# A change to a kernel

A Trainium2 kernel in raw Bass. Each change is traced through the code before it is run; then its result is given, and at the end why.

## The inputs

From the reference program:

~~~python
kernel_name = 'mk_gnn_preln_d1_gnn_r64_b75b6d'
_drawn_inputs = setup_inputs
def setup_inputs(seed: int=0):
    np.random.seed(seed)
    _w = jnp.asarray
    def _rec_inputs():
        import jax
        import jax.numpy as jnp
        _gk = jax.random.key(seed)
        x = -0.000202 + 1 * jax.random.normal(jax.random.fold_in(_gk, 1), (100000, 128), jnp.float32)
        src = jax.random.randint(jax.random.fold_in(_gk, 2), (50000,), 0, 100000, jnp.int32)
        dst = jax.random.randint(jax.random.fold_in(_gk, 3), (50000,), 0, 100000, jnp.int32)
        _o = jnp.argsort(dst, stable=True)
        src = src[_o]
        dst = dst[_o]
        edge_type_4 = jax.random.randint(jax.random.fold_in(_gk, 12), (50000,), 0, 4, jnp.int32)
        return (x, src, dst, edge_type_4)
    x, src, dst, edge_type_4 = _rec_inputs()
    def _L0_gnn_setup():
        import jax, jax.numpy as jnp
        import numpy as np
        N_NODES = 50000
        N_EDGES = 10000
        HIDDEN = 128
        EDGE_TYPES = 4
        key = jax.random.key(seed)
        ks = jax.random.split(key, 12)
        H, T = (HIDDEN, EDGE_TYPES)
        s1 = 1.0 / np.sqrt(2 * H)
        s2 = 1.0 / np.sqrt(H)
        return {'x': jax.random.normal(ks[0], (N_NODES, H), dtype=jnp.float32), 'edge_index': jax.random.randint(ks[1], (2, N_EDGES), 0, N_NODES, dtype=jnp.int64), 'edge_type': jax.random.randint(ks[2], (N_EDGES,), 0, T, dtype=jnp.int64), 'W1': jax.random.uniform(ks[3], (T, 2 * H, H), jnp.float32, -s1, s1), 'b1': jax.random.uniform(ks[4], (T, H), jnp.float32, -s1, s1), 'W2': jax.random.uniform(ks[5], (T, H, H), jnp.float32, -s2, s2), 'b2': jax.random.uniform(ks[6], (T, H), jnp.float32, -s2, s2), 'W_ih': jax.random.uniform(ks[7], (3 * H, H), jnp.float32, -s2, s2), 'W_hh': jax.random.uniform(ks[8], (3 * H, H), jnp.float32, -s2, s2), 'b_ih': jax.random.uniform(ks[9], (3 * H,), jnp.float32, -s2, s2), 'b_hh': jax.random.uniform(ks[10], (3 * H,), jnp.float32, -s2, s2)}
    _L0_gnn_all = _L0_gnn_setup()
    _L0_gnn_in = {k: v for k, v in _L0_gnn_all.items() if k in ('W1', 'b1', 'W2', 'b2', 'W_ih', 'W_hh', 'b_ih', 'b_hh')}
    del _L0_gnn_all
    return {'x': x, 'src': src, 'dst': dst, 'edge_type_4': edge_type_4, 'L0_gnn_W1': _L0_gnn_in['W1'], 'L0_gnn_b1': _L0_gnn_in['b1'], 'L0_gnn_W2': _L0_gnn_in['W2'], 'L0_gnn_b2': _L0_gnn_in['b2'], 'L0_gnn_W_ih': _L0_gnn_in['W_ih'], 'L0_gnn_W_hh': _L0_gnn_in['W_hh'], 'L0_gnn_b_ih': _L0_gnn_in['b_ih'], 'L0_gnn_b_hh': _L0_gnn_in['b_hh']}
def setup_inputs(seed=0):
    import zlib
    import numpy as np
    out = dict(_drawn_inputs(seed))
    spreads = {}
    factors = {'L0_gnn_b1': 27.024, 'L0_gnn_b2': 6.062, 'L0_gnn_b_hh': 4.909, 'L0_gnn_b_ih': 2.683}
    for name, (base, spread) in spreads.items():
        noise = np.random.default_rng([zlib.crc32(name.encode()), seed]).standard_normal(out[name].shape)
        drawn = base * np.exp(spread * noise) if base else spread * noise
        out[name] = jnp.asarray(drawn.astype(out[name].dtype))
    for name, factor in factors.items():
        out[name] = (out[name] * factor).astype(out[name].dtype)
    return out
~~~

## The kernel

This version passes the check below. Parts that the changes do not touch are left out, as marked.

~~~python
from contextlib import ExitStack
import concourse.bass as bass
from concourse import mybir
F32 = mybir.dt.float32
F32R = mybir.dt.float32r
I32 = mybir.dt.int32
ALU = mybir.AluOpType
ACT = mybir.ActivationFunctionType
AX_X = mybir.AxisListType.X
P = 128
D = 128
TYPES = 4
TILES = 4
GROUP = TILES * P
HALF = GROUP // 2
WIN = 64
EPS = 1e-5
RSQRT_SEED = 0x5F3759DF
CAP_TILES = 102
CAP = CAP_TILES * P
UNITS = 2 * CAP_TILES
PITCH = 272
ROW = 2 * D + 1
TAG = 2 * D
UNROLL = 8
HEAD = 64
LAG = 20
AHEAD = 7
MARGIN = 5
PIECES = (32, 16, 8)
LONGEST = PIECES[0]
VALUE_BITS = 17
KEY_ONE = 1 << 29
PICK_OPS = 22
SPAN = (1 << 12) - 1
WRITE_FROM = 16
WRITE_EVERY = 4
WRITE_HEAD = 112
LIST_HEAD = 128
LN_COLS = 32
LN_ROOTS = 12
def groups_of(rows):
    return -(-rows // GROUP)
def due(value):
    return not isinstance(value, int) or value > 0
def within(g, count):
    return not isinstance(g, int) or 0 <= g < count
def uses(g, slot, ring, inc):
    return (g - slot) * (inc // ring) + inc
def pipeline(nc, eng, last, loop_end, step, head=HEAD):
    for i in range(0, head):
        step(i, i % UNROLL)
    with nc.Fori(head, loop_end - UNROLL + 1, UNROLL, engines=[eng.engine], hint_back_edge=True) as i:
        for j in range(UNROLL):
            step(i + j, j)
    for i in range(loop_end, last + 1):
        step(i, i % UNROLL)
def gnn_layer(nc, x, edge_rows, dst_cols, dst_flat, types, W1, b1, W2, b2, WihT, WhhT, b_ih, b_hh, out):
    NODES = x.shape[0]
    NG = groups_of(NODES)
    EG = edge_rows.shape[1]
    ECOLS = EG * TILES
    EROWS = ECOLS * P
    SEGMENTS = -(-ECOLS // P)
    BOUNDS = 2 * NG
    BP = BOUNDS // 4
    LAST = NG - 1 + LAG + 2
    LOOP_END = (UNITS - 2) // UNROLL * UNROLL
    JUNK = TYPES * CAP
    WRITES = SEGMENTS * TYPES * 2 * len(PIECES)
    lists = nc.dram_tensor("lists", (JUNK + WRITES * P * LONGEST, 2), I32, kind="Internal").ap()
    DENSE = TYPES * CAP
    MROWS = DENSE + NG * GROUP
    messages = nc.dram_tensor("messages", (MROWS, PITCH), F32, kind="Internal").ap()
    node_sums = nc.dram_tensor("node_sums", (NG * GROUP + P, D), F32, kind="Internal").ap()
    starts_dram = nc.dram_tensor("starts", (P * 16,), I32, kind="Internal").ap()
    ctx = ExitStack()
    with ctx:
        def sb(name, shape, dt=F32):
            return ctx.enter_context(nc.sbuf_tensor(name, shape, dt))
        def sem(name):
            return ctx.enter_context(nc.semaphore(name))
# ... lines 83 to 112 left out
        picks = sb("picks", [P, (SEGMENTS - 1) * TYPES, 2, 2 * LONGEST], I32)
        rows_now = sb("rows_now", [P, UNROLL, 2, 2], I32)
        bound_i = sb("bound_i", [P, 4], I32)
        bound = sb("bound", [P, 4])
# ... lines 117 to 139 left out
        e_r = sb("e_r", [P, 2, 2 * P])
        e_msg = sb("e_msg", [P, UNROLL, 2, 260], F32R)
        bn = sb("bn", [P, 2, LN_COLS, 3])
        half_var = sb("half_var", [P, LN_COLS])
# ... lines 144 to 167 left out
        def borrow(buffer, at, width):
            return buffer.rearrange("p r w -> p (r w)")[:, at:at + width]
# ... lines 170 to 184 left out
        b2_two, b2_hi, b2_lo, b2_parts = (
            e_msg[:].rearrange("p r t w -> p (r t w)")[:, at * TYPES * D:(at + 1) * TYPES * D] for at in range(4))
        b2_two, b2_parts = b2_two.bitcast(F32), b2_parts.bitcast(F32)
        ends = n_d[:].rearrange("p r w -> p (r w)").bitcast(I32).rearrange("p (k e c) -> p k e c", k=SEGMENTS, e=2)
# ... lines 189 to 195 left out
        key_level = borrow(n_h[:], 7 * P, P).bitcast(I32)
        early = e_msg[:].rearrange("p r t w -> p (r t w)")[:, UNROLL // 2 * 520:].bitcast(F32)
        picks_0 = early[:, 0:4 * P].bitcast(I32).rearrange("p (t s w) -> p t s w", t=TYPES, s=2)
        real, kind_rows = early[:, 6 * P:7 * P], early[:, 7 * P:8 * P]
# ... lines 200 to 202 left out
        ROW_COLS = 2 * len(PIECES) * TYPES
# ... lines 204 to 239 left out
        bank = [ctx.enter_context(nc.psum_tensor(f"bank{b}", [P, GROUP], F32)) for b in range(8)]
# ... lines 241 to 305 left out
        e_gathered = [sem(f"e_gathered{s}") for s in range(UNROLL)]
        e_stored = [sem(f"e_stored{s}") for s in range(UNROLL)]
        ln_vared = sem("ln_vared")
        ln_seeded = sem("ln_seeded")
        ln_ops = sem("ln_ops")
        ln_rooted = sem("ln_rooted")
        ln_shifted = sem("ln_shifted")
        n_stats = sem("n_stats")
        e_tagged = sem("e_tagged")
        e_normed = sem("e_normed")
        e_turned = sem("e_turned")
# ... lines 317 to 348 left out
        N_WEIGHTS = 8
        N_SPLITS = 3
        NODE_TILES = NG * TILES
        LN_LAST = max(UNITS, NG - 1 + LAG - 8)
        LN_END = LN_LAST
        GENERAL_STEP = 16
        CHECK_STEP = 14
        block = ctx.enter_context(nc.Block())
        TAIL = NODES - (NG - 1) * GROUP
        parts = [(k, min(P, TAIL - k * P)) for k in range(TILES) if TAIL > k * P]
        def unit_rows(table, q, pair_):
            two = table[2 * pair_ * CAP:2 * (pair_ + 1) * CAP, :].rearrange("(t c) w -> c t w", t=2)
            return two[bass.ds((q - pair_) * (P // 2), P), :, :]
        def segment_of(q):
            return min(SEGMENTS - 1, -(-(q // 2 + 1 + MARGIN) // (P // TILES)) - 1)
        seg_rows = [min(P, ECOLS - k * P) for k in range(SEGMENTS)]
        @block.sync
        def _(sp):
            def load_segment(k):
                rows = slice(0, seg_rows[k])
                flat = slice(k * P * P, k * P * P + seg_rows[k] * P)
                sp.dma_start(type_rows[rows, k, :], types[0, flat].rearrange("(c p) -> c p", p=P)).then_inc(s_rows[k], 16)
                sp.dma_start(ends[rows, k, 1, :], dst_flat[flat].rearrange("(c p) -> c p", p=P)).then_inc(s_rows[k], 16)
# ... lines 372 to 383 left out
            sp.dma_start(bhh[:], b_hh).then_inc(s_weights, 16)
            sp.dma_start(b1_cols[:], b1.rearrange("t p -> p t"), allow_slow_non_contiguous=True).then_inc(s_weights, 16)
            sp.dma_start(b2_two[:], b2.rearrange("(a t) o -> a (t o)", a=1).to_broadcast([P, TYPES * D])
                         ).then_inc(s_weights, 16)
            def load_rows(q, m):
                s = m % UNROLL
                sp.dma_start(rows_now[:, s], unit_rows(lists, q, m % 2)).then_inc(l_loaded[s], 16)
            def wait_listed(k, pair_):
                sp.wait_ge(l_listed[k][pair_], 2 * len(PIECES) * 16)
            for q in range(2):
                wait_listed(0, q)
                load_rows(q, q)
            for n in range(2):
                sp.dma_start(pairs[:, n, :], dst_flat[n:n + EROWS].rearrange("(p c) -> p c", p=P)
                             ).then_inc(s_pairs, 16)
            def starts_and_general(i):
                if i == 7:
                    sp.wait_ge(s_starts_i, 1)
                    sp.dma_start(starts_dram.rearrange("(p c) -> p c", p=P), starts_i[:]).then_inc(s_starts_out, 16)
                    sp.wait_ge(s_starts_out, 16)
                    for n in range(2):
                        sp.dma_start(starts_two[:, n, :], starts_dram[4 * n:4 * n + 16 * BP]
                                     .rearrange("(p c) -> p c", p=BP)).then_inc(s_starts_two, 16)
                    sp.dma_start(starts[:], starts_dram[0:4 * BOUNDS].rearrange("(a n) -> a n", a=1)
                                 ).then_inc(s_starts, 16)
                if i == GENERAL_STEP:
                    sp.wait_ge(s_general, 1)
                    with sp.If(sp.value_load(general[:], min_val=0, max_val=1) > 0):
                        for k in range(SEGMENTS):
                            sp.dma_start(type_rows[0:seg_rows[k], k, :],
                                         types[0, k * P * P:k * P * P + seg_rows[k] * P].rearrange("(c p) -> c p", p=P)
                                         ).then_inc(g_typed, 16)
                        sp.wait_ge(g_blank, 1)
                        with sp.Fori(0, NODE_TILES) as n:
                            sp.dma_start(node_sums[bass.ds(n * P, P), :], g_zero).then_inc(g_cleared, 16)
                        sp.dma_start(node_sums[NG * GROUP:NG * GROUP + P, :], g_zero).then_inc(g_cleared, 16)
                        sp.wait_ge(g_scattered, 16 * ECOLS)
                        sp.dma_start(g_row_in, node_sums[0:P, :]).then_inc(g_loaded, 16)
                        with sp.Fori(0, NODE_TILES) as n:
                            sp.wait_ge(g_split, n + 1)
                            sp.dma_start(messages[bass.ds(n * P + DENSE, P), 0:ROW],
                                         g_row_out[:, 0:ROW]).then_inc(g_stored, 16)
                            sp.wait_ge(g_stored, 16 * n + 16)
                            sp.dma_start(g_row_in, node_sums[bass.ds(n * P + P, P), :]).then_inc(g_loaded, 16)
                        sp.wait_ge(g_starts, 1)
                    sp.wait_ge(s_starts, 16)
            def step(i, m):
                q, s = i + 2, (m + 2) % UNROLL
                if within(q, UNITS):
                    if isinstance(i, int):
                        if segment_of(q) > segment_of(q - 2):
                            wait_listed(segment_of(q), q % 2)
                        if due(q - 7):
                            sp.wait_ge(e_tagged, q - 7)
                    load_rows(q, m + 2)
                if isinstance(i, int) and i == LIST_HEAD - 1:
                    for k in range(segment_of(q) + 1, SEGMENTS):
                        for pair_ in range(2):
                            wait_listed(k, pair_)
                if isinstance(i, int):
                    starts_and_general(i)
                g, s = i - LAG + 2, (m - LAG + 2) % 4
                if within(g, NG):
                    firsts = nc.values_load_multi_w_load_instructions(
                        starts[0:1, bass.ds(8 * g, 8)], engines=[mybir.EngineType.SP],
                        min_val=0, max_val=MROWS - WIN, skip_runtime_bounds_check_because=
                        "check_inputs flags any start past its list's last window, and general_sums replaces them all")[1]
                    if isinstance(g, int):
                        for q in range(0 if g == 0 else min(g + AHEAD, UNITS), min(g + AHEAD + 1, UNITS)):
                            sp.wait_ge(e_stored[q % UNROLL], uses(q, q % UNROLL, UNROLL, 16))
                    else:
                        q, qs = g + AHEAD, (m - LAG + 2 + AHEAD) % UNROLL
                        sp.wait_ge(e_stored[qs], uses(q, qs, UNROLL, 16))
                    if isinstance(g, int) and due(g - 3):
                        sp.wait_ge(n_summed, g - 3)
                    for half in range(2):
                        for t in range(TYPES):
                            at = t % 2 * WIN
                            if half == 1 and t == 3 and within(g + LAG - 6, UNITS):
                                sp.wait_ge(e_tagged, g + LAG - 6)
                            sp.dma_start(n_win[at:at + WIN, s, 2 * half + t // 2, 0:ROW].bitcast(F32),
                                         messages[bass.ds(firsts[4 * half + t], WIN), 0:ROW]
                                         ).then_inc(n_windowed[s], 16)
            pipeline(nc, sp, LAST, LOOP_END, step, LIST_HEAD)
            for s in range(4):
                last = (NG - 1 - s) // 4 * 4 + s
                extra = 16 * (len(parts) - 1) if last == NG - 1 else 0
                sp.wait_ge(n_stored[s], uses(last, s, 4, 16) + extra)
        @block.gpsimd
        def _(pool):
            G = nc.gpsimd
            G.iota(iota_i[:], pattern=[[1, HALF]], base=0, channel_multiplier=0)
            G.iota(part_i[:], pattern=[[0, 1]], base=0, channel_multiplier=1)
            G.iota(spread_rows.rearrange("p (a n k) -> p a n k", a=3, k=2), pattern=[[0, 3], [1, TYPES * CAP // P // 3], [0, 2]],
                   base=0, channel_multiplier=0).then_inc(s_spread, 1)
            G.iota(spare_i[:, 0:SEGMENTS * ROW_COLS], pattern=[[P * LONGEST, SEGMENTS * ROW_COLS]], base=JUNK,
                   channel_multiplier=LONGEST)
            G.iota(list_base_i, pattern=[[CAP, TYPES]], base=0, channel_multiplier=0)
            G.iota(base_i[:], pattern=[[HALF, 2 * NG]], base=0, channel_multiplier=0)
            G.iota(bound_i[:], pattern=[[HALF, 4]], base=0, channel_multiplier=4 * HALF)
            G.iota(limit_i[:], pattern=[[0, 16]], base=(AHEAD + 1) // 2 * P, channel_multiplier=P)
            G.iota(bound_line_i, pattern=[[HALF, 4 * P]], base=0, channel_multiplier=0)
            G.memset(three_halves[:], 1.5)
            G.memset(g_power[:], -0.5).then_inc(s_iota, 1)
            def write_half(h):
                job, side = h // 2, h % 2
                k, t = job // TYPES, job % TYPES
                rows = slice(0, seg_rows[k])
                source = (picks_0[rows, t, side, :] if k == 0 else picks[rows, job - TYPES, side, :])
                for z, size in enumerate(PIECES):
                    at = 2 * (LONGEST - size) if side else 0
                    written = l_listed[k][t // 2] if side else l_left[job % 2]
                    G.indirect_dma_start(lists, bass.IndirectOffsetOnAxis(ap=list_rows[rows, k, z, side, t:t + 1], axis=0),
                                         source[:, at:at + 2 * size], None).then_inc(written, 16)
            def wait_half(h):
                job, side = h // 2, h % 2
                pool.wait_ge(s_pick, PICK_OPS * (job + 1))
                pool.wait_ge(s_rowed, 1 if job < TYPES else SEGMENTS)
                if side:
                    pool.wait_ge(l_left[job % 2], (job // 2 + 1) * len(PIECES) * 16)
            def gather(q, m, ends_):
                s = m % UNROLL
                for end in ends_:
                    for t in range(2):
                        G.indirect_dma_start(e_x[:, s, 2 * end + t, :], None, x,
                                             bass.IndirectOffsetOnAxis(ap=rows_now[:, s, t, end:end + 1], axis=0)
                                             ).then_inc(e_gathered[s], 16)
            def transfers_may_start(turn):
                pool.wait_ge(l_gated, turn)
                G.tensor_tensor(gate_word[:, 0:1], g_power[0:1, 0:1], g_power[0:1, 0:1], ALU.add).then_inc(l_gated, 1)
            def general_sums():
                pool.wait_ge(s_general, 1)
                with pool.If(pool.value_load(general[:], min_val=0, max_val=1) > 0):
                    pool.wait_ge(g_cleared, 16 * (NODE_TILES + 1))
                    G.tensor_tensor(gate_word[:, 1:2], g_power[0:1, 0:1], g_power[0:1, 0:1], ALU.add).then_inc(g_gated, 1)
                    with pool.Fori(0, ECOLS) as c:
                        pool.wait_ge(g_indexed, c + 1)
                        pool.wait_ge(g_gated, 3 * c + 1)
                        G.tensor_tensor(gate_word[:, 1:2], g_power[0:1, 0:1], g_power[0:1, 0:1], ALU.add).then_inc(g_gated, 1)
                        for end in range(2):
                            G.indirect_dma_start(g_x[:, end, :], None, x,
                                                 bass.IndirectOffsetOnAxis(ap=g_idx[:, end:end + 1], axis=0)
                                                 ).then_inc(g_xed, 16)
                        G.indirect_dma_start(g_sum, None, node_sums,
                                             bass.IndirectOffsetOnAxis(ap=g_idx[:, 2:3], axis=0)).then_inc(g_fetched, 16)
                        pool.wait_ge(g_vared, c + 1)
                        G.tensor_tensor(g_rstd[:], g_var[:], g_power[:], ALU.pow).then_inc(g_rooted, 1)
                        pool.wait_ge(g_summed, c + 1)
                        pool.wait_ge(g_gated, 3 * c + 2)
                        G.tensor_tensor(gate_word[:, 1:2], g_power[0:1, 0:1], g_power[0:1, 0:1], ALU.add).then_inc(g_gated, 1)
                        G.indirect_dma_start(node_sums, bass.IndirectOffsetOnAxis(ap=g_idx[:, 2:3], axis=0),
                                             g_sum, None).then_inc(g_scattered, 16)
                        pool.wait_ge(g_scattered, 16 * c + 16)
                        pool.wait_ge(g_gated, 3 * c + 3)
                        G.tensor_tensor(gate_word[:, 1:2], g_power[0:1, 0:1], g_power[0:1, 0:1], ALU.add).then_inc(g_gated, 1)
            pool.wait_ge(s_iota, 1)
            G.tensor_tensor(gate_word[:, 0:1], g_power[0:1, 0:1], g_power[0:1, 0:1], ALU.add).then_inc(l_gated, 1)
            pool.wait_ge(s_padded, 16)
            for h in range(2 * TYPES):
                wait_half(h)
                transfers_may_start(h + 1)
                write_half(h)
            def relative_tags(g, m):
                s = m % 4
                if not within(g, NG):
                    return
                if isinstance(g, int) and g == 0:
                    pool.wait_ge(s_bases, 1)
                pool.wait_ge(n_windowed[s], uses(g, s, 4, 128))
                if due(g - 1):
                    pool.wait_ge(n_seled, g - 1)
                G.tensor_tensor(n_rel[:, s % 2, :].rearrange("p (h k) -> p h k", h=2),
                                n_win[:, s, :, TAG].bitcast(F32).rearrange("p (h k) -> p h k", h=2),
                                base[:, bass.ds(2 * g, 2)].unsqueeze(2).to_broadcast([P, 2, 2]), ALU.add).then_inc(n_reled, 1)
            def inverse_roots(i, m):
                first = i - 5
                if m % 4 != 1 or not within(first, LN_END):
                    return
                slot = (m - 5) % UNROLL // 4
                made = [0]
                def linked(ins, count=1):
                    made[0] += count
                    ins.then_inc(ln_ops, count)
                    pool.wait_ge(ln_ops, first * (LN_ROOTS // 4) + made[0])
                pool.wait_ge(ln_seeded, first + 4)
                for old, new in ((root, root2), (root2, root), (root, None)):
                    linked(G.tensor_tensor(root_t[:], old[:], old[:], ALU.mult))
                    linked(G.tensor_tensor(root_u[:], root_t[:], half_var[:], ALU.mult))
                    linked(G.tensor_tensor(root_t[:], three_halves[:], root_u[:], ALU.subtract), 1 if new is not None else 2)
                    if new is not None:
                        linked(G.tensor_tensor(new[:], root_t[:], old[:], ALU.mult))
                if due(first - 4):
                    pool.wait_ge(e_normed, first - 4)
                if due(first - LAG + 5):
                    pool.wait_ge(n_normed, first - LAG + 5)
                G.tensor_tensor(rstd[:, slot, :], root_t[:], root[:], ALU.mult).then_inc(ln_rooted, 4)
            def half_of(i):
                if not isinstance(i, int) or i < WRITE_FROM or (i - WRITE_FROM) % WRITE_EVERY:
                    return None
                h = 2 * TYPES + (i - WRITE_FROM) // WRITE_EVERY
                return h if h < 2 * TYPES * SEGMENTS else None
            def step(i, m):
                h = half_of(i)
                if within(i, UNITS):
                    pool.wait_ge(l_loaded[m % UNROLL], uses(i, m % UNROLL, UNROLL, 16))
                    if due(i - 7):
                        pool.wait_ge(e_normed, i - 7)
                if h is not None:
                    wait_half(h)
                transfers_may_start(i + 1 + 2 * TYPES)
                if within(i, UNITS):
                    gather(i, m, (0,))
                relative_tags(i - LAG + 1, m - LAG + 1)
                if within(i, UNITS):
                    gather(i, m, (1,))
                if h is not None:
                    write_half(h)
                inverse_roots(i, m)
                if isinstance(i, int) and i == 3:
                    pool.wait_ge(s_rank_i, 1)
                    for b in range(4):
                        for k, table in enumerate((dst_flat[0:EROWS], types[0, :])):
                            G.indirect_dma_start(found[:, k, b, :], None, table.rearrange("(c p) -> c p", p=P),
                                                 bass.IndirectOffsetOnAxis(ap=rank_i[:, b:b + 1], axis=0)
                                                 ).then_inc(s_found, 16)
                if isinstance(i, int) and i == GENERAL_STEP:
                    general_sums()
            pipeline(nc, pool, LAST, LOOP_END, step, WRITE_HEAD)
        @block.vector
        def _(dve):
            V = nc.vector
            chain = [0]
            def link(ins):
                chain[0] += 1
                ins.then_inc(s_prep, 1)
                dve.wait_ge(s_prep, chain[0])
            def begin():
                V.memset(counted[:], 0.0)
                V.memset(first_f[:], 0.0)
                V.memset(last_f[:], 0.0)
                V.memset(turn_mask[:], 0)
                V.memset(odd[:], 0.0)
                V.memset(bn[:], 0.0)
                V.memset(ones128[:], 1.0)
                dve.wait_ge(s_iota, 1)
                link(V.tensor_copy(part[:], part_i[:]))
                link(V.tensor_copy(iota[:], iota_i[:]))
                V.tensor_scalar(above_r[:], iota[:, 0:P], part[:], None, ALU.is_gt)
                V.tensor_copy(ones_r[:], ones128[:])
                V.tensor_scalar(value_mask[:], part_i[:], 0.0, float((1 << VALUE_BITS) - 1), ALU.mult, ALU.add)
                V.tensor_scalar(level_mask[:], part_i[:], 0.0, float(SPAN << VALUE_BITS), ALU.mult, ALU.add)
                V.tensor_copy(spare_rows, spare_rows_i)
                V.tensor_copy(list_base, list_base_i)
                link(V.tensor_scalar(ident[:], iota[:, 0:P], part[:], None, ALU.is_equal))
                V.tensor_tensor(turn_mask[:, 1:2], value_mask[:], level_mask[:], ALU.bitwise_or)
            def count_segment(k):
                rows = slice(0, seg_rows[k])
                dve.wait_ge(s_rows[k], 32)
                link(V.tensor_scalar(real[rows, :], ends[rows, k, 1, :], float(NODES), None, ALU.is_lt))
                link(V.scalar_tensor_tensor(out=kind_rows[rows, :], in0=type_rows[rows, k, :], scalar=1.0,
                                            in1=real[rows, :], op0=ALU.add, op1=ALU.mult))
                for t in range(TYPES):
                    ins = V.tensor_scalar(masks[rows, k, t, :], kind_rows[rows, :], float(t + 1), None, ALU.is_equal)
                link(ins)
                V.memset(counted[rows, k, TYPES:], 1.0)
                link(V.tensor_reduce(counted[rows, k, 0:TYPES], masks[rows, k, :, :].bitcast(F32), AX_X, ALU.add))
                V.tensor_copy(counted_r[:, k, :], counted[:, k, :]).then_inc(s_counted, 1)
            def turn_sources():
                dve.wait_ge(s_edges, 16)
                V.tensor_copy(src_f.rearrange("p (g j) -> p g j", j=TILES), edge_cols[:, :, 0:TILES]).then_inc(s_src, 1)
# ... lines 654 to 694 left out
                def after(n):
                    dve.wait_ge(s_pick, PICK_OPS * job + n)
# ... lines 697 to 730 left out
            def keep_records():
                dve.wait_ge(s_dst, 16)
                V.tensor_copy(dst_f[:], dst_i[:])
                for k in range(2):
                    V.tensor_copy(records[:, :, k:k + 1].rearrange("p (g j) a -> p g (j a)", j=TILES),
                                  edge_cols[:, :, k * TILES:(k + 1) * TILES])
# ... lines 737 to 766 left out
            def rank_bounds():
                V.tensor_copy(bound[:], bound_i[:])
                link(V.tensor_copy(bound_line, bound_line_i))
                for k in range(SEGMENTS):
                    rows = slice(0, seg_rows[k])
                    ins = V.tensor_scalar(passed[rows, k, :], bound_line[rows, :], last_f[rows, k:k + 1], None, ALU.is_gt)
                ins.then_inc(s_passed, 1)
                dve.wait_ge(s_ranked, 1)
                link(V.tensor_copy(ranked[:], bank[3][:, 0:4 * (TYPES + 1)].rearrange("p (b t) -> p b t", b=4)))
                V.tensor_scalar(rank_i[:], ranked[:, :, TYPES], float(ECOLS - 1), None, ALU.min).then_inc(s_rank_i, 1)
            def list_totals():
                link(V.tensor_copy(listed[:], bank[3][:, 64:64 + SEGMENTS * TYPES].rearrange("p (k t) -> p k t", k=SEGMENTS)))
                for k in range(1, SEGMENTS):
                    link(V.tensor_tensor(listed[:, k, :], listed[:, k, :], listed[:, k - 1, :], ALU.add))
            def find_starts():
                dve.wait_ge(s_found, 16 * 8)
                link(V.tensor_copy(found_f, found))
                link(V.tensor_tensor(smaller, found_f[:, 0], bound[:].unsqueeze(2).to_broadcast([P, 4, P]), ALU.is_lt))
                for t in range(TYPES):
                    link(V.scalar_tensor_tensor(out=mine, in0=found_f[:, 1], scalar=float(t), in1=smaller,
                                                op0=ALU.is_equal, op1=ALU.mult))
                    link(V.tensor_reduce(count[:, :, t:t + 1].rearrange("p b a -> p (b a)"), mine, AX_X, ALU.add))
                    link(V.scalar_tensor_tensor(out=starts_f[:, :, t], in0=ranked[:, :, t], scalar=float(t * CAP),
                                                in1=count[:, :, t], op0=ALU.add, op1=ALU.add))
                V.tensor_copy(starts_i[:], starts_f[:].rearrange("p b t -> p (b t)")).then_inc(s_starts_i, 1)
# ... lines 792 to 830 left out
            def general_sums():
                dve.wait_ge(s_general, 1)
                with dve.If(dve.value_load(general[:], min_val=0, max_val=1) > 0):
# ... lines 834 to 885 left out
                    with dve.Fori(0, NODE_TILES) as n:
                        dve.wait_ge(g_loaded, 16 * n + 16)
                        V.tensor_copy(g_row_out[:, 0:D].bitcast(F32R), g_row_in)
                        V.tensor_copy(g_row_out[:, TAG:ROW], g_tag[:]).then_inc(g_blank, 1)
                        dve.wait_ge(g_blank, 2 * n + 3)
                        V.tensor_scalar(g_tag[:], g_tag[:], float(P), None, ALU.add).then_inc(g_blank, 1)
# ... lines 892 to 899 left out
            def tile_pair_stats(slot, col, rows):
                return V.bn_stats(bn[:, slot, col:col + 2, :].rearrange("p k c -> p (k c)"),
                                  rows.rearrange("p t d -> p d t"))
            def edge_stats(q, m):
                s, r = m % UNROLL, m % 4
                dve.wait_ge(e_gathered[s], uses(q, s, UNROLL, 64))
                for k in range(0, 4, 2):
                    last = tile_pair_stats(s // 4, 8 * r + k, e_x[:, s, k:k + 2, :])
                return last
            def node_stats(g, m, batch_m):
                s, r, slot = m % UNROLL, batch_m % 4, batch_m % UNROLL // 4
                tail = isinstance(g, int) and g == NG - 1
                dve.wait_ge(n_loaded[s], uses(g, s, UNROLL, 16) + (16 * (len(parts) - 1) if tail else 0))
                for k in range(0, TILES, 2):
                    last = tile_pair_stats(slot, 8 * r + 4 + k,
                                           n_x[:, s, k * D:(k + 2) * D].rearrange("p (t d) -> p t d", t=2))
                return last
            def ln_part(i, m, place):
                third = m % 4
                first = i - third - 4
                if third == 3 or not within(first, LN_END):
                    return
                slot = (m - third - 4) % UNROLL // 4
                if (third, place) == (0, 5):
                    dve.wait_ge(n_stats, min(i, LN_LAST) if isinstance(i, int) else i)
                    if due(first):
                        dve.wait_ge(ln_rooted, first)
                    V.tensor_scalar(half_var[:], bn[:, slot, :, 2], 0.5 / D, 0.5 * EPS, ALU.mult, ALU.add
                                    ).then_inc(ln_vared, 4)
                elif (third, place) == (0, 7):
                    dve.wait_ge(ln_vared, first + 4)
                    V.tensor_scalar(root[:].bitcast(I32), half_var[:].bitcast(I32), -0.5, float(RSQRT_SEED - (1 << 22)),
                                    ALU.mult, ALU.add).then_inc(ln_seeded, 4)
                elif (third, place) == (2, 3):
                    dve.wait_ge(ln_rooted, first + 4)
                    V.scalar_tensor_tensor(out=shift[:, slot, :], in0=bn[:, slot, :, 1], scalar=-1.0, in1=rstd[:, slot, :],
                                           op0=ALU.mult, op1=ALU.mult).then_inc(ln_shifted, 4)
            def step(i, m):
                g, s = i - LAG - 2, (m - LAG - 2) % 4
                if within(g, NG):
                    dve.wait_ge(n_back, g + 1)
                    if due(g - 3):
                        dve.wait_ge(n_stored[s], uses(g - 4, s, 4, 16))
                    V.tensor_tensor(n_out[:, s, :], n_xh[:, s, :], bank[BHN][:], ALU.subtract).then_inc(n_outed, 1)
                q, s = i - 10, (m - 10) % UNROLL
                if within(q, UNITS):
                    dve.wait_ge(e_high, q + 1)
                    V.tensor_tensor(e_msg[:, s, :, D:2 * D],
                                    bank[BE1][:, message_part].rearrange("p (t d) -> p t d", t=2),
                                    e_msg[:, s, :, 0:D].bitcast(F32), ALU.subtract).then_inc(e_low, 1)
                ln_part(i, m, 0)
                g, s = i - LAG + 1, (m - LAG + 1) % 4
                if within(g, NG):
                    dve.wait_ge(n_reled, g + 1)
                    if due(g - 1):
                        dve.wait_ge(n_summed, g - 1)
                    for k in range(4):
                        ins = V.tensor_scalar(n_sel[:, s % 2, k, :], iota[:], n_rel[:, s % 2, k:k + 1], None, ALU.is_equal)
                    ins.then_inc(n_seled, 1)
                ln_part(i, m, 1)
                last = None
                if within(i - 1, UNITS):
                    last = edge_stats(i - 1, m - 1)
                g, s = i - LAG, (m - LAG) % 2
                if within(g, NG):
                    dve.wait_ge(n_red, g + 1)
                    dve.wait_ge(n_gate_hn, g + 1)
                    if due(g - 1):
                        dve.wait_ge(n_ned, g - 1)
                    V.scalar_tensor_tensor(out=n_t[:, s, :], in0=bank[BHN][:], scalar=bhh[:, 2:3], in1=n_r[:, s, :],
                                           op0=ALU.add, op1=ALU.mult).then_inc(n_ted, 1)
                ln_part(i, m, 2)
                g, s = i - LAG + 1, (m - LAG + 1) % UNROLL
                if within(g, NG):
                    dve.wait_ge(n_normed, g + 1)
                    V.tensor_tensor(n_xh[:, s % 4, :], n_h[:, s % 2, :], n_x[:, s, :], ALU.add).then_inc(n_xhed, 1)
                ln_part(i, m, 3)
                if within(g, NG):
                    dve.wait_ge(n_hhi, g + 1)
                    V.tensor_tensor(n_h_lo[:, s % 2, :], bank[BT[s % 2]][:], n_h_hi[:, s % 2, :].bitcast(F32),
                                    ALU.subtract).then_inc(n_hlo, 1)
                ln_part(i, m, 4)
                if within(g, NG):
                    dve.wait_ge(n_ahi, g + 1)
                    V.tensor_tensor(n_a_lo[:, s % 2, :], bank[BA][:], n_a_hi[:, s % 2, :].bitcast(F32),
                                    ALU.subtract).then_inc(n_alo, 1)
                g, s = i - LAG, (m - LAG) % 2
                if within(g, NG):
                    dve.wait_ge(n_gate_in, g + 1)
                    dve.wait_ge(n_ted, g + 1)
                    V.tensor_tensor(n_t[:, s, :], bank[BIN][:], n_t[:, s, :], ALU.add).then_inc(n_ued, 1)
                if within(i - LAG + 8, NG):
                    last = node_stats(i - LAG + 8, m - LAG + 8, m - 1)
                if last is not None:
                    last.then_inc(n_stats, 1)
                q, s = i - 4, (m - 4) % UNROLL
                if within(q, UNITS):
                    if due(q - 7):
                        dve.wait_ge(e_stored[s], uses(q - 8, s, UNROLL, 16))
                    V.tensor_copy(e_msg[:, s, :, TAG].bitcast(F32), rows_now[:, s, :, 1]).then_inc(e_tagged, 1)
                ln_part(i, m, 5)
                g, s = i - LAG, (m - LAG) % 2
                if within(g, NG):
                    dve.wait_ge(n_ned, g + 1)
                    V.tensor_tensor(n_d[:, s, :], bank[BT[s]][:], n_n[:, s, :], ALU.subtract).then_inc(n_ded, 1)
                ln_part(i, m, 6)
                if within(g, NG):
                    dve.wait_ge(n_zed, g + 1)
                    dve.wait_ge(n_ded, g + 1)
                    if due(g - 1):
                        dve.wait_ge(n_back, g - 1)
                    V.tensor_tensor(n_e[:, s, :], n_d[:, s, :], n_zc[:, s, :], ALU.mult).then_inc(n_eed, 1)
                ln_part(i, m, 7)
                if isinstance(i, int) and i == 0:
                    keep_records()
                    for k in range(1, SEGMENTS):
                        count_segment(k)
                        key_segment(k)
                        row_segment(k)
                for job in jobs_of(i):
                    pick_job(job)
                if isinstance(i, int) and i == 1:
                    rank_bounds()
                if isinstance(i, int) and i == 5:
                    find_starts()
                if isinstance(i, int) and i == CHECK_STEP:
                    check_inputs()
                if isinstance(i, int) and i == GENERAL_STEP:
                    general_sums()
            def jobs_of(i):
                if not isinstance(i, int) or not 1 <= i < CHECK_STEP:
                    return range(0)
                total, steps = TYPES * (SEGMENTS - 1), CHECK_STEP - 1
                return range(TYPES + total * (i - 1) // steps, TYPES + total * i // steps)
            begin()
            turn_sources()
            count_segment(0)
            key_segment(0)
            row_segment(0)
            for job in range(TYPES):
                pick_job(job)
            prepare_weights()
            pipeline(nc, dve, LAST, LOOP_END, step)
        @block.scalar
        def _(act):
            A = nc.scalar
            act.wait_ge(s_weights, 16 * N_WEIGHTS)
            for full, high in ((whh, whh_hi), (wih, wih_hi), (b2_two, b2_hi)):
                A.activation(high[:], full[:], ACT.Copy).then_inc(s_split, 1)
            def wait_norm(i, m):
                third = (m - 7) % 4
                act.wait_ge(ln_shifted, i - 7 - third + 4)
                return (m - 7) % UNROLL // 4, 8 * third
            def normalise_edges(i, m, tiles):
                q, s = i - 7, (m - 7) % UNROLL
                if not within(q, UNITS):
                    return
                slot, col = wait_norm(i, m)
                if 0 in tiles and due(q - 1):
                    act.wait_ge(e_turned, q - 1)
                for k in tiles:
                    last = A.activation(e_h[:, s % 2, k, :], e_x[:, s, k, :], ACT.Relu,
                                        scale=rstd[:, slot, col + k:col + k + 1], bias=shift[:, slot, col + k:col + k + 1])
                if 3 in tiles:
                    last.then_inc(e_normed, 1)
            def normalise_nodes(i, m, tiles):
                g, s = i - LAG + 2, (m - LAG + 2) % UNROLL
                if not within(g, NG):
                    return
                slot, col = wait_norm(i, m)
                if 0 in tiles and isinstance(g, int) and g == 0:
                    act.wait_ge(s_pick, PICK_OPS * SEGMENTS * TYPES)
                if 0 in tiles and due(g - 1):
                    act.wait_ge(n_turned, g - 1)
                    act.wait_ge(n_xhed, g - 1)
# ... lines 1075 to 1081 left out
            def load_x(i, m):
                g, s = i - LAG + 9, (m - LAG + 9) % UNROLL
                if not within(g, NG):
                    return
                if due(g - 7):
                    act.wait_ge(n_xhed, g - 7)
                if isinstance(g, int) and g == NG - 1:
                    for k, rows in parts:
                        act.dma_start(n_x[0:rows, s, k * D:(k + 1) * D],
# ... lines 1091 to 1095 left out
            def store_messages(i, m):
                q, s = i - 10, (m - 10) % UNROLL
                if within(q, UNITS):
                    act.wait_ge(e_low, q + 1)
                    act.dma_start(unit_rows(messages, q, m % 2)[:, :, 0:ROW], e_msg[:, s, :, 0:ROW].bitcast(F32)
                                  ).then_inc(e_stored[s], 16)
            def store_out(i, m):
                g, s = i - LAG - 2, (m - LAG - 2) % 4
                if not within(g, NG):
                    return
                act.wait_ge(n_outed, g + 1)
                if isinstance(g, int) and g == NG - 1:
                    for k, rows in parts:
                        act.dma_start(out[g * GROUP + k * P:g * GROUP + k * P + rows, :],
                                      n_out[0:rows, s, k * D:(k + 1) * D]).then_inc(n_stored[s], 16)
                else:
                    act.dma_start(out[bass.ds(g * GROUP, GROUP), :].rearrange("(k p) d -> p k d", p=P),
                                  n_out[:, s, :].rearrange("p (k d) -> p k d", k=TILES)).then_inc(n_stored[s], 16)
            def step(i, m):
                normalise_edges(i, m, (0, 1, 2))
                g, s = i - LAG, (m - LAG) % 2
                if within(g, NG):
                    act.wait_ge(n_gate_r, g + 1)
# ... lines 1119 to 1123 left out
                q, s = i - 8, (m - 8) % 2
                if within(q, UNITS):
                    act.wait_ge(e_turned, q + 1)
                    if due(q - 1):
                        act.wait_ge(e_hid, q - 1)
                    A.activation(e_ht[:, s, :], bank[BE0][:], ACT.Copy).then_inc(e_evaced, 1)
                g, s = i - LAG + 1, (m - LAG + 1) % 2
                if within(g, NG):
                    act.wait_ge(n_turned, g + 1)
# ... lines 1133 to 1140 left out
                q, s = i - 9, (m - 9) % 2
                if within(q, UNITS):
                    act.wait_ge(e_hid, q + 1)
                    if due(q - 1):
# ... lines 1145 to 1150 left out
                normalise_nodes(i, m, (1, 2))
                g, s = i - LAG, (m - LAG) % 2
                if within(g, NG):
                    act.wait_ge(n_ued, g + 1)
# ... lines 1155 to 1163 left out
                q, s = i - 9, (m - 9) % UNROLL
                if within(q, UNITS):
                    act.wait_ge(e_messaged, q + 1)
                    act.wait_ge(e_tagged, q + 1)
                    A.activation(e_msg[:, s, :, 0:D], bank[BE1][:, message_part].rearrange("p (t d) -> p t d", t=2),
                                 ACT.Copy).then_inc(e_high, 1)
            pipeline(nc, act, LAST, LOOP_END, step)
        @block.tensor
        def _(pe):
            T = nc.tensor
# ... lines 1174 to 1178 left out
            def place_segment(k):
                pe.wait_ge(s_counted, k + 1)
                o = bank[2][0:seg_rows[k], k * TYPES:(k + 1) * TYPES]
                for earlier in range(k):
                    T.matmul(o, ones_r[:, 0:seg_rows[k]], counted_r[:, earlier, 0:TYPES], start=earlier == 0, stop=False)
                T.matmul(o, above_r[:, 0:seg_rows[k]], counted_r[:, k, 0:TYPES], start=k == 0, stop=True).then_inc(s_based, 1)
# ... lines 1185 to 1197 left out
            def product(o, w_hi, w_lo, v_hi, v_lo, start, stop):
                T.matmul(o, w_hi, v_hi, start=start, stop=False)
                T.matmul(o, w_hi, v_lo, start=False, stop=False)
                return T.matmul(o, w_lo, v_hi, start=False, stop=stop)
            def gate(b, row, s, sources):
                cols = slice(row * D, (row + 1) * D)
                for n, source in enumerate(sources):
                    w_hi, w_lo, v_hi, v_lo = {"h": (whh_hi, whh_lo, n_h_hi, n_h_lo),
                                              "a": (wih_hi, wih_lo, n_a_hi, n_a_lo)}[source]
                    last = product(bank[b][:], w_hi[:, cols], w_lo[:, cols], v_hi[:, s, :], v_lo[:, s, :],
                                   n == 0, n == len(sources) - 1)
                return last
# ... lines 1210 to 1238 left out
            def step(i, m):
                g, s = i - LAG, (m - LAG) % 2
                if within(g, NG):
                    pe.wait_ge(n_hlo, g + 1)
# ... lines 1243 to 1251 left out
                q, s = i - 8, (m - 8) % 2
                if within(q, UNITS):
                    pe.wait_ge(e_normed, q + 1)
                    if due(q):
# ... lines 1256 to 1258 left out
                    last.then_inc(e_turned, 1)
                g, s = i - LAG + 1, (m - LAG + 1) % 2
                if within(g, NG):
                    pe.wait_ge(n_normed, g + 1)
# ... lines 1263 to 1268 left out
                    if due(g):
                        pe.wait_ge(n_alo, g)
                    w = (m - LAG + 1) % 4
                    for half in range(2):
                        o = bank[BA][:, half * HALF:(half + 1) * HALF]
# ... lines 1274 to 1278 left out
                q, s = i - 9, (m - 9) % 2
                if within(q, UNITS):
                    pe.wait_ge(e_evaced, q + 1)
                    if due(q):
# ... lines 1283 to 1288 left out
                    last.then_inc(e_hid, 1)
                g, s = i - LAG, (m - LAG) % 2
                if within(g, NG):
                    if due(g):
# ... lines 1293 to 1296 left out
                q, s = i - 9, (m - 9) % 2
                if within(q, UNITS):
                    pe.wait_ge(e_relued, q + 1)
                    first = 2 * ((m - 9) % 2)
# ... lines 1301 to 1305 left out
                    last.then_inc(e_messaged, 1)
                g, s = i - LAG - 1, (m - LAG - 1) % 2
                if within(g, NG):
                    pe.wait_ge(n_eed, g + 1)
# ... lines 1310 to 1315 left out
                    last.then_inc(n_back, 1)
                if isinstance(i, int) and i == CHECK_STEP:
                    pe.wait_ge(s_odd, 1)
                    T.matmul(bank[BT[0]][0:1, 0:1], ones128[:, 0:1], odd_sum[:], start=True, stop=True
                             ).then_inc(s_odd_summed, 1)
                if isinstance(i, int) and i == GENERAL_STEP:
                    general_sums()
            pipeline(nc, pe, LAST, LOOP_END, step)
def kernel(**inputs):
# ... lines 1325 to 1351 left out
    args = [nc.dram_tensor(f"in_{name}", a.shape, mybir.dt.from_np(a.dtype), kind="ExternalInput").ap()
            for name, a in arrays.items()]
    out = nc.dram_tensor("out_0", arrays["x"].shape, F32, kind="ExternalOutput").ap()
# ... lines 1355 to 1358 left out
~~~

## The check

Each version is built for the chip and then run in the instruction-level simulator with its race detector on. The run must end, and the outputs must be finite and agree with the reference within bounds. A version can fail by a data race, a semaphore race, a deadlock, NaN or inf, wrong values, a read of memory that it has not written, or a refusal by the build. The simulator fills memory that was never written with NaN and refuses most reads of bytes that still belong to an earlier tile.

## Change 1, to the kernel above

~~~diff
--- before.py
+++ after.py
@@ -434,6 +434,7 @@
                         if segment_of(q) > segment_of(q - 2):
                             wait_listed(segment_of(q), q % 2)
                         if due(q - 7):
+                            sp.wait_ge(n_stats, q - 7)
                             sp.wait_ge(e_tagged, q - 7)
                     load_rows(q, m + 2)
                 if isinstance(i, int) and i == LIST_HEAD - 1:
@@ -460,6 +461,7 @@
                         for t in range(TYPES):
                             at = t % 2 * WIN
                             if half == 1 and t == 3 and within(g + LAG - 6, UNITS):
+                                sp.wait_ge(n_stats, g + LAG - 6)
                                 sp.wait_ge(e_tagged, g + LAG - 6)
                             sp.dma_start(n_win[at:at + WIN, s, 2 * half + t // 2, 0:ROW].bitcast(F32),
                                          messages[bass.ds(firsts[4 * half + t], WIN), 0:ROW]
@@ -555,6 +557,14 @@
                 G.tensor_tensor(n_rel[:, s % 2, :].rearrange("p (h k) -> p h k", h=2),
                                 n_win[:, s, :, TAG].bitcast(F32).rearrange("p (h k) -> p h k", h=2),
                                 base[:, bass.ds(2 * g, 2)].unsqueeze(2).to_broadcast([P, 2, 2]), ALU.add).then_inc(n_reled, 1)
+            def wait_tags(q, m):
+                s = m % UNROLL
+                if within(q, UNITS) and due(q - 7):
+                    pool.wait_ge(e_stored[s], uses(q - 8, s, UNROLL, 16))
+            def write_tags(q, m):
+                s = m % UNROLL
+                if within(q, UNITS):
+                    G.tensor_copy(e_msg[:, s, :, TAG].bitcast(F32), rows_now[:, s, :, 1]).then_inc(e_tagged, 1)
             def inverse_roots(i, m):
                 first = i - 5
                 if m % 4 != 1 or not within(first, LN_END):
@@ -593,7 +603,9 @@
                 transfers_may_start(i + 1 + 2 * TYPES)
                 if within(i, UNITS):
                     gather(i, m, (0,))
+                wait_tags(i - 4, m - 4)
                 relative_tags(i - LAG + 1, m - LAG + 1)
+                write_tags(i - 4, m - 4)
                 if within(i, UNITS):
                     gather(i, m, (1,))
                 if h is not None:
@@ -992,11 +1004,6 @@
                     last = node_stats(i - LAG + 8, m - LAG + 8, m - 1)
                 if last is not None:
                     last.then_inc(n_stats, 1)
-                q, s = i - 4, (m - 4) % UNROLL
-                if within(q, UNITS):
-                    if due(q - 7):
-                        dve.wait_ge(e_stored[s], uses(q - 8, s, UNROLL, 16))
-                    V.tensor_copy(e_msg[:, s, :, TAG].bitcast(F32), rows_now[:, s, :, 1]).then_inc(e_tagged, 1)
                 ln_part(i, m, 5)
                 g, s = i - LAG, (m - LAG) % 2
                 if within(g, NG):
~~~

### Trace

1. The hunks, in order.
 - SP, load guard: adds `sp.wait_ge(n_stats, q - 7)` before the `e_tagged` wait.
 - SP, window loop: adds `sp.wait_ge(n_stats, g + LAG - 6)` before its `e_tagged` wait.
 - Pool: new `wait_tags` (waits `e_stored[s]`) and `write_tags` (reads `rows_now[:, s, :, 1]`, writes `e_msg[:, s, :, TAG]`, increments `e_tagged`).
 - Pool step: calls them with `(i - 4, m - 4)` on either side of `relative_tags`.
 - DVE: the same copy, its `e_stored` wait and its increment are removed.

2. First SP hunk. `load_rows(q, m + 2)` overwrites the `rows_now` slot last used by unit q-8. That slot has two kinds of reader: the tag copy, and the four gathers that take offsets from it. Formerly DVE ran `edge_stats` (waiting `e_gathered[s]` to 64 per use) before its tag copy, so `e_tagged` covered both. Does the Pool copy still cover the gathers? Issuing them on Pool earlier proves nothing about DMA completion, so `e_tagged` alone would not. The added `n_stats` must do it. DVE step 1 runs `edge_stats(0)` and increments once, so while edges run, step i brings the count to i, and count q-7 means `edge_stats(q-8)` is done. For q=8: `n_stats` 1 means unit 0's gathers have landed, and `e_tagged` 1 means tag 0 has been read. A step with both edge and node stats still increments once (`last.then_inc(n_stats, 1)`), so the count does not run ahead. Both readers are covered.

3. Second SP hunk, for loop trips. Symbolic steps skip the first guard. At step i, g = i-18, so the wait is for i-4. The next step loads q = i+3 and needs q-7 = i-4. At the boundary, step 127 waits for 123 and step 128 loads q=130, which replaces unit 122 and needs 123. In the tail i is an int again and the first guard returns. The last load, q=203, needs 196. Exact everywhere.

4. Slots and values of the Pool copy. With UNITS=204, NG=196 and LAST=217, tags run q=0 at step 4 to q=203 at step 207, before LAST. In the loop from 112, j=0 gives q=i-4, s=4, and `uses(q - 8, 4, 8, 16)` is (i-16)*2+16: at 112 this is 208, which is 13 uses of 16. Unit 100 is the 13th use of slot 4. Correct. For q=8, the first with `due(q - 7)`, the value is 16: unit 0's store has finished.

5. Does Pool read `rows_now` after it is loaded? Pool step q waits `l_loaded[m % UNROLL]` for unit q, four steps before tag q. SP reloads that slot only after `e_tagged` q+1. Both sides close.

6. Does removing DVE's `e_stored` wait expose `e_msg`? DVE writes `e_msg[:, s, :, D:2 * D]` after `e_high` q+1; ACT makes `e_high` after `act.wait_ge(e_tagged, q + 1)`; Pool makes that after `e_stored` for q-8. ACT's own write to columns 0:D has the same guard. The store reads the tag column after `e_low`, which follows `e_high`, which follows `e_tagged`. Closed transitively.

7. Startup aliases. `b2_two`, `b2_hi`, `b2_lo`, `b2_parts` occupy columns 0 to 2047 of `e_msg`, inside slots 0 to 3 (520 each). DVE's program order used to keep the tags behind `prepare_weights()`. What holds Pool step 4? Pool step 3 has `pool.wait_ge(s_rank_i, 1)`, incremented at the end of `rank_bounds` in DVE step 1, after `prepare_weights`. The Trainium skill's VectorE page warns that back-to-back DVE work is not a data fence, but its queue is strict FIFO, and `rank_bounds` itself waits on `s_ranked` from PE and on linked ops in between. The body of `prepare_weights` is left out. ACT's high halves precede `s_split`; the lines that consume it are not printed.

8. Upper half. `picks_0` starts at slot 4; `real` and `kind_rows` are columns 768 to 1023 of that half, mostly slot 5. Tag 4 comes at Pool step 8. Segment 0's left halves are waited through `l_left` by Pool; the right ones reach `l_listed[0]` 96, which SP waits for before loading units 0 and 1, and Pool waits `l_loaded` for those. `count_segment(k)` ends at DVE step 0, before `s_rank_i`. If `find_starts` (DVE step 5) borrows here, Pool step 8 waits `e_normed` 1, which follows `ln_shifted` 4 from DVE step 6. Ordered.

9. Other users of `e_tagged` as evidence of DVE progress. ACT step i got DVE step i-5 from it; `wait_norm` asks `ln_shifted` from DVE step i-1-third, at least i-4, so nothing is lost. SP step i got about DVE step i-2; before writing `n_win` it waits `e_stored` for q = g+7 = i-11, whose `e_low` comes from DVE step i-1. At g=0 it waits for units 0 to 7, so DVE step 17. Stronger.

10. Could Pool now deadlock? At step i it waits for the store of unit i-12, issued at ACT step i-2 after DVE step i-2. `inverse_roots` already makes Pool step i wait for DVE step i-1 (`ln_seeded`). DVE step i-2 needs `n_reled` from Pool step i-2. Windows for `relative_tags` at Pool step i come from SP step i-1, which needs `e_tagged` i-5, the tag of unit i-6, made in Pool step i-2. ACT needs tag q at step q+9, five steps after Pool writes it. Every edge goes backwards.

11. Legality and semaphores. The GPSIMD page lists `tensor_copy` among its operations; both operands are SBUF, int32 to fp32, on equal partitions with [P, 2] shapes. Each Q7 core reads and writes its own 16 partitions. `e_tagged` has one incrementer in the printed lines, Pool; `n_stats` only DVE. The store of unit q on `e_stored[s]` follows Pool's wait for q-8, through the tag. No wait can be met by a mixture.

12. Weighing. No fault was found. The riskiest new access is Pool's tag write into `e_msg` slots 0 to 3, which alias startup scratch, closed by `pool.wait_ge(s_rank_i, 1)` in step 3; next is the reload of `rows_now` over gather offsets, closed by `sp.wait_ge(n_stats, q - 7)`. The remaining doubt is in the omitted bodies. The forecast is a pass.

Verdict before the run: it passes the check (chance of passing: 85 in 100).

### Result

The version passed the check. It also gave the right result on a Trainium2 chip.

## Why change 1 passed

A near version failed with a data race:

~~~text
RaceCondition: Single-core race (core 0)
WRITE(rows_now) without proper synchronization with prior op READ(rows_now) that updates e_gathered1 to 16, but this WRITE only waited on e_gathered1 >= 0. The current op is SDMA packets on HWDGE queue of SP (qSPDynamicHW) engines 0,1,2,3,4,5,6,7,8,9,10,11,12,13,14,15 (#30 on engine 0).
Prior Instruction I-8620 :  PL DMACopy out=[dt.float32@e_x_set+512:[[4096, 128], [1, 128]]] in=[dt.float32@in_x_set:[[128, 100000], [1, 128]], dt.int32@rows_now_set+4:[[32, 128], [1, 1]], R[Pool_last_index_8618]] queue=qPoolDynamic mode=Copy oob_is_err=True cce_op=AluOpType.bypass single_packet=False ant_dge_precooked=False  update:S[e_gathered1]+=16
[cut]
~~~

From that version to this one:

~~~diff
--- before.py
+++ after.py
@@ -435,4 +435,5 @@
                             wait_listed(segment_of(q), q % 2)
                         if due(q - 7):
+                            sp.wait_ge(n_stats, q - 7)
                             sp.wait_ge(e_tagged, q - 7)
                     load_rows(q, m + 2)
@@ -461,4 +462,5 @@
                             at = t % 2 * WIN
                             if half == 1 and t == 3 and within(g + LAG - 6, UNITS):
+                                sp.wait_ge(n_stats, g + LAG - 6)
                                 sp.wait_ge(e_tagged, g + LAG - 6)
                             sp.dma_start(n_win[at:at + WIN, s, 2 * half + t // 2, 0:ROW].bitcast(F32),
~~~

The change could most easily have broken at the reload of `rows_now`. Four indirect DMAs per unit take their offsets from a slot, and SP overwrites it for unit q, eight units later. In the passing kernel DVE made `e_tagged` after `edge_stats` had waited `e_gathered[s]` to 64 per use, so `sp.wait_ge(e_tagged, q - 7)` proved that the gathers were complete. The tag copy on Pool waits for no gather. Pool's having issued those DMAs earlier is not completion: the Trainium skill's DMA page says that the ordering a kernel author has is the completion semaphore.

The near version lacked only the two `n_stats` waits. Its message names the pair: a gather into `e_x` that reads `rows_now_set+4`, slot 1, against an SP write that waited on `e_gathered1 >= 0`. The write is likely unit 9's load. Slot 0 likely escaped because tag 0 follows Pool's `s_rank_i` wait, and DVE raises `s_rank_i` after `edge_stats(0)`.

With `sp.wait_ge(n_stats, q - 7)`, count q-7 follows `edge_stats(q - 8)`, so all four gathers from the slot have landed. The second wait, on `g + LAG - 6`, gives the next symbolic step the same bound. The message shows a missing edge to slot 1; a run lacking only the second wait is not run. The deciding rule comes from the skill page and the code.

The trace in hindsight. The forecast was right. Step 2 decided it, and step 3's indices recount correctly (123 for q=130, 196 for q=203).

Step 8, "mostly slot 5", is false: columns 768 to 1023 lie wholly in slot 5, which spans 520 to 1039 of that half.

Step 10, "already makes Pool step i wait for DVE step i-1", is false for three steps in four: `if m % 4 != 1` returns first. The steps it names still point backwards.

Steps 7 and 8 leaned on left-out bodies (`prepare_weights`, other scratch borrowers); the passing run settles those for the simulator, and the chip run gave the right result.

To carry over. When a copy whose semaphore frees a buffer moves to another engine, list the DMA completions that the old engine had waited for before that increment, and check that the reuse still waits for each of them.
